# A change to a kernel

A Trainium2 kernel in raw Bass. Each change is traced through the code before it is run; then its result is given, and at the end why.

## The inputs

From the reference program:

~~~python
kernel_name = 'mk_dlrm_tower_d1_rec_r8_6b107f'
~~~

The reference program's inputs, by name, type and shape:

~~~text
r_dense_features: float32 [512, 128]
ids: int32 [512, 26]
tbl_0: float32 [125000, 128]
tbl_1: float32 [12500, 128]
tbl_2: float32 [1000, 128]
tbl_3: float32 [12500, 128]
tbl_4: float32 [1000, 128]
tbl_5: float32 [1250, 128]
tbl_6: float32 [1000, 128]
tbl_7: float32 [12500, 128]
tbl_8: float32 [1250, 128]
tbl_9: float32 [1250, 128]
tbl_10: float32 [12500, 128]
tbl_11: float32 [1250, 128]
tbl_12: float32 [1250, 128]
tbl_13: float32 [1000, 128]
tbl_14: float32 [1000, 128]
tbl_15: float32 [1250, 128]
tbl_16: float32 [1250, 128]
tbl_17: float32 [1000, 128]
tbl_18: float32 [1000, 128]
tbl_19: float32 [12500, 128]
tbl_20: float32 [1250, 128]
tbl_21: float32 [12500, 128]
tbl_22: float32 [12500, 128]
tbl_23: float32 [1000, 128]
tbl_24: float32 [1000, 128]
tbl_25: float32 [1250, 128]
W_top1: float32 [607, 512]
b_top1: float32 [512]
W_top2: float32 [512, 256]
b_top2: float32 [256]
W_top3: float32 [256, 1]
~~~

## The kernel

This version passes the check below.

~~~python
from contextlib import ExitStack
import numpy as np
import concourse.bass as bass
from concourse import mybir
F32 = mybir.dt.float32
F32R = mybir.dt.float32r
I32 = mybir.dt.int32
ALU = mybir.AluOpType
ACT = mybir.ActivationFunctionType
P = 128
BATCH, DIM, FIELDS = 512, 128, 26
TILES = BATCH // P
SLOTS = FIELDS + 1
HALF = (SLOTS - 1) // 2
H1, H2 = 512, 256
ONEHOT = [2, 4, 6, 13, 14, 17, 18, 23, 24]
GATHERED = [f for f in range(FIELDS) if f not in ONEHOT]
NOH = len(ONEHOT)
FIXED = 1 + NOH
OH_ROWS = 1000
OH_PART = 125
OH_CH = OH_ROWS // OH_PART
OH_HALF = OH_CH * DIM // 2
OH_SPLIT = BATCH // 2
DVE_CH = [OH_CH - 1 - j % 2 for j in range(NOH)]
GROUP = [3, 3, 3, 3, 3, 2]
GROUPS = len(GROUP)
TURN_BANKS = 3
GROUP_AT = [sum(GROUP[:i]) for i in range(GROUPS + 1)]
assert GROUP_AT[-1] == len(GATHERED) and GROUPS % TURN_BANKS == 0 and GROUPS <= NOH - 2 and SLOTS % 2 == 1
NEAR = SLOTS - HALF
ZCH = 3
ZF = SLOTS // ZCH
ZK = ZF * HALF
ETS = SLOTS + 1
BLK = 32
QUADS = P // BLK
NT1, NT2 = H1 // P, H2 // P
def slot_fields():
    return [0] + [1 + f for f in ONEHOT] + [1 + f for f in GATHERED]
def w1_pair_rows():
    of = slot_fields()
    rows = []
    for f in range(SLOTS):
        for step in range(1, HALF + 1):
            a, b = sorted((of[f], of[(f + step) % SLOTS]))
            if a == 0:
                rows.append(DIM + b - 1)
            else:
                i, j = a - 1, b - 1
                rows.append(DIM + FIELDS + i * FIELDS - i * (i + 1) // 2 + j - i - 1)
    return rows
def dlrm_tower(nc, ids, ids_oh, dense_t, oh_tables, tables, w1_pairs, w1_dense, w2, w3, b1, b2, ident, rows, out):
    ctx = ExitStack()
    with ctx:
        def sb(name, shape, dt=F32):
            return ctx.enter_context(nc.sbuf_tensor(name, shape, dt))
        def psum(name, shape):
            return ctx.enter_context(nc.psum_tensor(name, shape, F32))
        def sem(name):
            return ctx.enter_context(nc.semaphore(name))
        ids_sb = sb("ids_sb", [P, TILES * FIELDS], I32)
        ids_bc = sb("ids_bc", [OH_PART, NOH, BATCH], I32)
        ident_sb = sb("ident_sb", [P, P])
        rows_sb = sb("rows_sb", [OH_PART, 2 * OH_CH + 1])
        raw = sb("raw", [OH_PART, 2, OH_CH * DIM])
        hi = sb("hi", [OH_PART, 2, OH_CH, DIM], F32R)
        lo = sb("lo", [OH_PART, 2, OH_CH, DIM], F32R)
        onehot = sb("onehot", [OH_PART, 2, OH_CH, BATCH], F32R)
        dist = sb("dist", [OH_PART, BATCH])
        fixed = sb("fixed", [P, FIXED, BATCH])
        got = sb("got", [P, len(GATHERED), DIM])
        vecs = sb("vecs", [P, P, ETS])
        zfull = sb("zfull", [P, SLOTS + HALF, BLK])
        pairs = sb("pairs", [P, SLOTS, HALF])
        zt = sb("zt", [ZK, ZCH, P])
        w1p_sb = sb("w1p_sb", [ZK, ZCH, H1])
        w1d_sb = sb("w1d_sb", [P, 2, H1])
        w1s_sb = sb("w1s_sb", [P, H1])
        w2_sb = sb("w2_sb", [P, NT1, H2])
        w3_sb = sb("w3_sb", [P, NT2])
        b1_sb = sb("b1_sb", [P, NT1])
        b2_sb = sb("b2_sb", [P, NT2])
        h1 = sb("h1", [P, NT1, P])
        h2 = sb("h2", [P, NT2, BATCH])
        y_sb = sb("y_sb", [P, TILES])
        turn_ps = [psum(f"turn_ps{i}", [P, 512]) for i in range(TURN_BANKS)]
        gram_ps = psum("gram_ps", [P, BLK, BLK])
        zt_ps = psum("zt_ps", [P, 512])
        h1_ps = [psum(f"h1_ps{i}", [P, 512]) for i in range(2)]
        h2_at = [h1_ps[m][:, 0:P] for m in range(NT2)]
        def turn_bank(t, i):
            return zt_ps if isinstance(t, int) and t == 1 and i == 3 else turn_ps[i % TURN_BANKS]
        y_ps = zt_ps[:, ZCH * P:ZCH * P + TILES]
        ids_in = sem("ids_in")
        rows_in = sem("rows_in")
        bc_in = [sem(f"bc_in{j}") for j in range(NOH)]
        table_in = [sem(f"table_in{i}") for i in range(2)]
        table0_in = [sem(f"table0_in{i}") for i in range(2)]
        ident_in = sem("ident_in")
        dense_in = sem("dense_in")
        weights_in = sem("weights_in")
        gathered = [sem(f"gathered{i}") for i in range(GROUPS)]
        hi_ready = sem("hi_ready")
        lo_ready = sem("lo_ready")
        oh_dve = sem("oh_dve")
        dist_ready = sem("dist_ready")
        oh_act = sem("oh_act")
        looked_up = sem("looked_up")
        fixed_ready = sem("fixed_ready")
        last_fixed = sem("last_fixed")
        turned = sem("turned")
        vecs_fixed = sem("vecs_fixed")
        vecs_moved = sem("vecs_moved")
        gram_cleared = sem("gram_cleared")
        gram_done = sem("gram_done")
        z_ready = sem("z_ready")
        near_ready = sem("near_ready")
        pairs_ready = sem("pairs_ready")
        zt_done = sem("zt_done")
        zt_ready = sem("zt_ready")
        w1_summed = sem("w1_summed")
        h1_done = sem("h1_done")
        h1a_ready = sem("h1a_ready")
        h1b_ready = sem("h1b_ready")
        h2_done = sem("h2_done")
        h2_ready = sem("h2_ready")
        h2_far_ready = sem("h2_far_ready")
        y_done = sem("y_done")
        y_ready = sem("y_ready")
        out_done = sem("out_done")
        def walk(f0, f1):
            z = zfull[:]
            return bass.AP(z.tensor, z.offset + BLK + (BLK + 1) * f0, [z.ap[0], [BLK + 1, f1 - f0], [BLK, HALF]])
        block = ctx.enter_context(nc.Block())
        @block.sync
        def _(sp):
            sp.dma_start(ids_sb[:], ids).then_inc(ids_in, 16)
            sp.dma_start(rows_sb[:], rows).then_inc(rows_in, 16)
            for j in range(NOH):
                if j >= 2:
                    sp.wait_ge(lo_ready, j - 1)
                if j >= 1:
                    sp.dma_start(ids_bc[:, j, :], ids_oh[j:j + 1, :].to_broadcast([OH_PART, BATCH])).then_inc(bc_in[j], 16)
                    sp.dma_start(raw[:, j % 2, :], oh_tables[j]).then_inc(table_in[j % 2], 16)
                if j == 1:
                    sp.dma_start(ident_sb[:], ident).then_inc(ident_in, 16)
            sp.dma_start(fixed[:, 0, :], dense_t).then_inc(dense_in, 16)
            for there, here in ((w1p_sb, w1_pairs), (w1d_sb, w1_dense), (w2_sb, w2), (w3_sb, w3), (b1_sb, b1), (b2_sb, b2)):
                sp.dma_start(there[:], here).then_inc(weights_in, 16)
            sp.wait_ge(y_ready, 1)
            sp.dma_start(out, y_sb[:]).then_inc(out_done, 16)
            sp.wait_ge(out_done, 16)
        @block.gpsimd
        def _(pool):
            pool.wait_ge(ids_in, 16)
            for t in range(TILES):
                for i in range(GROUPS):
                    if t > 0:
                        pool.wait_ge(turned, GROUPS * (t - 1) + i + 1)
                    for k in range(GROUP_AT[i], GROUP_AT[i + 1]):
                        at = t * FIELDS + GATHERED[k]
                        nc.gpsimd.indirect_dma_start(
                            out=got[:, k, :], out_offset=None, in_=tables[k],
                            in_offset=bass.IndirectOffsetOnAxis(ap=ids_sb[:, at:at + 1], axis=0),
                        ).then_inc(gathered[i], 16)
        @block.scalar
        def _(act):
            act.dma_start(ids_bc[:, 0, :], ids_oh[0:1, :].to_broadcast([OH_PART, BATCH])).then_inc(bc_in[0], 16)
            for half in range(2):
                act.dma_start(raw[:, 0, half * OH_HALF:(half + 1) * OH_HALF],
                              oh_tables[0][:, half * OH_HALF:(half + 1) * OH_HALF]).then_inc(table0_in[half], 16)
            def look_up(j):
                if j < NOH:
                    if j > 0:
                        act.wait_ge(table_in[j % 2], 16 * ((j + 1) // 2))
                    if j >= 2:
                        act.wait_ge(looked_up, j - 1)
                    for half in range(2 if j == 0 else 1):
                        c0, c1 = (half * OH_CH // 2, (half + 1) * OH_CH // 2) if j == 0 else (0, OH_CH)
                        if j == 0:
                            act.wait_ge(table0_in[half], 16)
                        nc.scalar.activation(hi[:, j % 2, c0:c1].rearrange("p c d -> p (c d)"),
                                             raw[:, j % 2, c0 * DIM:c1 * DIM], ACT.Copy).then_inc(hi_ready, 1)
                    act.wait_ge(bc_in[j], 16)
                    act.wait_ge(rows_in, 16)
                    for c in range(DVE_CH[j], OH_CH):
                        n = sum(OH_CH - m for m in DVE_CH[:j]) + c - DVE_CH[j]
                        if n > 0:
                            act.wait_ge(oh_act, n)
                        nc.scalar.activation(dist[:], ids_bc[:, j, :], ACT.Square,
                                             bias=rows_sb[:, OH_CH + c:OH_CH + c + 1]).then_inc(dist_ready, 1)
                        act.wait_ge(dist_ready, n + 1)
                        nc.scalar.activation(onehot[:, j % 2, c, :], dist[:], ACT.Relu,
                                             bias=rows_sb[:, 2 * OH_CH:], scale=-1.0).then_inc(oh_act, 1)
                if j >= 1:
                    act.wait_ge(looked_up, j)
                    nc.scalar.activation(fixed[:, j, :], h1_ps[(j - 1) % 2][:, 0:BATCH],
                                         ACT.Copy).then_inc(fixed_ready, 1)
            def move_group(t, i):
                act.wait_ge(turned, GROUPS * t + i + 1)
                nc.scalar.activation(
                    vecs[:, :, FIXED + GROUP_AT[i]:FIXED + GROUP_AT[i + 1]].rearrange("d b s -> d s b"),
                    turn_bank(t, i)[:, 0:GROUP[i] * P].rearrange("d (s b) -> d s b", s=GROUP[i]),
                    ACT.Copy).then_inc(vecs_moved, 1)
            def move_fixed(t):
                nc.scalar.activation(vecs[:, :, 0:FIXED].rearrange("d b s -> d s b"),
                                     fixed[:, :, bass.ds(t * P, P)], ACT.Copy).then_inc(vecs_fixed, 1)
            def relu_h1a(t):
                act.wait_ge(h1_done, 2 * t + 1)
                for n in range(NT1 // 2):
                    nc.scalar.activation(h1[:, n, :], h1_ps[0][:, n * P:(n + 1) * P], ACT.Relu,
                                         bias=b1_sb[:, n:n + 1]).then_inc(h1a_ready, 1)
            def relu_h2(t):
                act.wait_ge(h2_done, NT2 * t + 1)
                nc.scalar.activation(h2[:, 0, bass.ds(t * P, P)], h2_at[0], ACT.Relu, bias=b2_sb[:, 0:1]).then_inc(h2_ready, 1)
            def near_pairs(t):
                act.wait_ge(z_ready, 2 * t + 1)
                nc.scalar.activation(pairs[:, 0:NEAR, :], walk(0, NEAR), ACT.Copy).then_inc(near_ready, 1)
            for j in range(NOH):
                look_up(j)
                if 2 <= j < GROUPS + 2:
                    move_group(0, j - 2)
            act.wait_ge(fixed_ready, NOH - 1)
            act.wait_ge(dense_in, 16)
            nc.scalar.activation(vecs[:, :, 0:NOH].rearrange("d b s -> d s b"), fixed[:, 0:NOH, 0:P],
                                 ACT.Copy).then_inc(vecs_fixed, 1)
            act.wait_ge(weights_in, 6 * 16)
            act.wait_ge(gram_done, 1)
            for i in range(4):
                move_group(1, i)
            near_pairs(0)
            act.wait_ge(looked_up, NOH + 1)
            nc.scalar.activation(fixed[:, NOH, OH_SPLIT:], h1_ps[NOH % 2][:, 0:BATCH - OH_SPLIT],
                                 ACT.Copy).then_inc(fixed_ready, 1)
            act.wait_ge(fixed_ready, NOH)
            act.wait_ge(last_fixed, 1)
            def rest_of(t):
                move_fixed(t)
                move_group(t, 4)
                relu_h1a(t - 1)
                move_group(t, 5)
                relu_h2(t - 1)
                near_pairs(t)
            with act.Fori(1, TILES - 1) as t:
                rest_of(t)
                act.wait_ge(gram_done, t + 1)
                for i in range(4):
                    move_group(t + 1, i)
            rest_of(TILES - 1)
            relu_h1a(TILES - 1)
            relu_h2(TILES - 1)
            act.wait_ge(y_done, 1)
            nc.scalar.activation(y_sb[:], y_ps, ACT.Copy).then_inc(y_ready, 1)
        @block.vector
        def _(dve):
            nc.vector.memset(gram_ps[:], 0.0).then_inc(gram_cleared, 1)
            for j in range(NOH):
                dve.wait_ge(bc_in[j], 16)
                dve.wait_ge(rows_in, 16)
                if j >= 2:
                    dve.wait_ge(looked_up, j - 1)
                for c in range(DVE_CH[j]):
                    nc.vector.tensor_scalar(onehot[:, j % 2, c, :], ids_bc[:, j, :], rows_sb[:, c:c + 1], None,
                                            ALU.is_equal).then_inc(oh_dve, 1)
                    if c == (3 if j > 0 else DVE_CH[0] - 1):
                        dve.wait_ge(hi_ready, j + 2)
                        nc.vector.tensor_tensor(lo[:, j % 2].rearrange("p c d -> p (c d)"), raw[:, j % 2, :],
                                                hi[:, j % 2].rearrange("p c d -> p (c d)"),
                                                ALU.subtract).then_inc(lo_ready, 1)
            dve.wait_ge(looked_up, NOH)
            last_sums = h1_ps[(NOH - 1) % 2]
            nc.vector.tensor_copy(vecs[:, :, NOH], last_sums[:, 0:P]).then_inc(vecs_fixed, 1)
            nc.vector.tensor_copy(fixed[:, NOH, P:OH_SPLIT], last_sums[:, P:OH_SPLIT]).then_inc(last_fixed, 1)
            dve.wait_ge(weights_in, 6 * 16)
            nc.vector.tensor_tensor(w1s_sb[:], w1d_sb[:, 0, :], w1d_sb[:, 1, :], ALU.add).then_inc(w1_summed, 1)
            def pair_products(t):
                later = not (isinstance(t, int) and t == 0)
                dve.wait_ge(gram_done, t + 1)
                if later:
                    dve.wait_ge(near_ready, t)
                    dve.wait_ge(pairs_ready, t)
                nc.vector.transpose(zfull[:, 0:SLOTS, :], gram_ps[:, :, 0:SLOTS].rearrange("q b g -> q g b")
                                    ).then_inc(z_ready, 1)
                nc.vector.transpose(zfull[:, SLOTS:, :], gram_ps[:, :, 0:HALF].rearrange("q b g -> q g b")
                                    ).then_inc(z_ready, 1)
                dve.wait_ge(z_ready, 2 * t + 2)
                if later:
                    dve.wait_ge(zt_done, t)
                nc.vector.tensor_copy(pairs[:, NEAR:, :], walk(NEAR, SLOTS)).then_inc(pairs_ready, 1)
            def zt_copy(t):
                dve.wait_ge(zt_done, t + 1)
                if not (isinstance(t, int) and t == 0):
                    dve.wait_ge(h1_done, 2 * t)
                nc.vector.tensor_copy(zt[:].rearrange("k c b -> k (c b)"), zt_ps[0:ZK, 0:ZCH * P]
                                      ).then_inc(zt_ready, 1)
            def relu_h1b(t):
                dve.wait_ge(h1_done, 2 * t + 2)
                if not (isinstance(t, int) and t == 0):
                    dve.wait_ge(h2_done, NT2 * t)
                for n in range(NT1 // 2, NT1):
                    m = n - NT1 // 2
                    nc.vector.tensor_scalar(h1[:, n, :], h1_ps[1][:, m * P:(m + 1) * P], b1_sb[:, n:n + 1], 0.0,
                                            ALU.add, ALU.max).then_inc(h1b_ready, 1)
            def relu_h2_far(t):
                dve.wait_ge(h2_done, NT2 * t + 2)
                nc.vector.tensor_scalar(h2[:, 1, bass.ds(t * P, P)], h2_at[1], b2_sb[:, 1:2], 0.0, ALU.add, ALU.max
                                        ).then_inc(h2_far_ready, 1)
            pair_products(0)
            zt_copy(0)
            relu_h1b(0)
            with dve.Fori(1, TILES - 1) as t:
                pair_products(t)
                relu_h2_far(t - 1)
                zt_copy(t)
                relu_h1b(t)
            pair_products(TILES - 1)
            relu_h2_far(TILES - 2)
            zt_copy(TILES - 1)
            relu_h1b(TILES - 1)
            relu_h2_far(TILES - 1)
        @block.tensor
        def _(pe):
            def look_up(j, bank, b0, b1):
                for c in range(OH_CH):
                    if c < DVE_CH[j]:
                        pe.wait_ge(oh_dve, sum(DVE_CH[:j]) + c + 1)
                    else:
                        pe.wait_ge(oh_act, sum(OH_CH - m for m in DVE_CH[:j]) + c - DVE_CH[j] + 1)
                    if c == 0:
                        pe.wait_ge(hi_ready, j + 2 if j > 0 else 1)
                    if j == 0 and c == OH_CH // 2:
                        pe.wait_ge(hi_ready, 2)
                    nc.tensor.matmul(bank[:, 0:b1 - b0], hi[:, j % 2, c, :], onehot[:, j % 2, c, b0:b1],
                                     start=(c == 0), stop=False)
                pe.wait_ge(lo_ready, j + 1)
                for c in range(OH_CH):
                    last = nc.tensor.matmul(bank[:, 0:b1 - b0], lo[:, j % 2, c, :], onehot[:, j % 2, c, b0:b1],
                                            start=False, stop=(c == OH_CH - 1))
                last.then_inc(looked_up, 1)
            def turn_group(t, i):
                pe.wait_ge(gathered[i], 16 * GROUP[i] * t + 16 * GROUP[i])
                if not (isinstance(t, int) and (t == 0 and i < TURN_BANKS or t == 1 and i == 3)):
                    pe.wait_ge(vecs_moved, GROUPS * t + i + 1 - TURN_BANKS)
                for k in range(GROUP[i]):
                    last = nc.tensor.transpose(turn_bank(t, i)[:, k * P:(k + 1) * P], got[:, GROUP_AT[i] + k, :],
                                               ident_sb[:])
                last.then_inc(turned, 1)
            def gram(t):
                pe.wait_ge(vecs_fixed, t + 2)
                pe.wait_ge(vecs_moved, GROUPS * t + GROUPS)
                if not (isinstance(t, int) and t == 0):
                    pe.wait_ge(z_ready, 2 * t)
                for b in range(BLK):
                    for j in range(QUADS):
                        v = vecs[:, BLK * j + b, 0:SLOTS]
                        last = nc.tensor.matmul(gram_ps[BLK * j:BLK * j + SLOTS, b, 0:SLOTS], v, v,
                                                start=True, stop=True)
                last.then_inc(gram_done, 1)
            def turn_pairs(t):
                pe.wait_ge(near_ready, t + 1)
                for c in range(ZCH):
                    if ZF * (c + 1) > NEAR >= ZF * c:
                        pe.wait_ge(pairs_ready, t + 1)
                    last = nc.tensor.transpose(zt_ps[0:ZK, c * P:(c + 1) * P],
                                               pairs[:, ZF * c:ZF * (c + 1), :].rearrange("b f s -> b (f s)"),
                                               ident_sb[:])
                last.then_inc(zt_done, 1)
            def layer1_dense(t):
                for n in range(NT1):
                    bank, col = h1_ps[n // 2], (n % 2) * P
                    nc.tensor.matmul(bank[:, col:col + P], w1s_sb[:, n * P:(n + 1) * P],
                                     fixed[:, 0, bass.ds(t * P, P)], start=(n % 2 == 0), stop=False,
                                     skip_group_check=True)
            def layer1_pairs(t, parts):
                pe.wait_ge(zt_ready, t + 1)
                for n in parts:
                    bank, col = h1_ps[n // 2], (n % 2) * P
                    for c in range(ZCH):
                        last = nc.tensor.matmul(bank[:, col:col + P], w1p_sb[:, c, n * P:(n + 1) * P], zt[:, c, :],
                                                start=False, stop=(c == ZCH - 1), skip_group_check=True)
                    if n % 2 == 1:
                        last.then_inc(h1_done, 1)
            def layer2(t):
                for m in range(NT2):
                    for n in range(NT1):
                        if m == 0 and n == 0:
                            pe.wait_ge(h1a_ready, NT1 // 2 * (t + 1))
                        if m == 0 and n >= NT1 // 2:
                            pe.wait_ge(h1b_ready, NT1 // 2 * t + n - NT1 // 2 + 1)
                        last = nc.tensor.matmul(h2_at[m], w2_sb[:, n, m * P:(m + 1) * P],
                                                h1[:, n, :], start=(n == 0), stop=(n == NT1 - 1))
                    last.then_inc(h2_done, 1)
            def banks_free(t):
                pe.wait_ge(h2_ready, t + 1)
                pe.wait_ge(h2_far_ready, t + 1)
            def layer3(t):
                for m in range(NT2):
                    pe.wait_ge(h2_far_ready if m else h2_ready, t + 1)
                    last = nc.tensor.matmul(y_ps[:, t:t + 1], h2[:, m, t * P:(t + 1) * P], w3_sb[:, m:m + 1],
                                            start=(m == 0), stop=(m == NT2 - 1))
                if t == TILES - 1:
                    last.then_inc(y_done, 1)
            early = {1: [(0, 0)], 2: [(0, 1)], 3: [(0, 2)], 4: [(0, 3)], 5: [(0, 4)], 6: [(0, 5), (1, 0)], 7: [(1, 1), (1, 2)]}
            for j in range(NOH - 1):
                if j >= 2:
                    pe.wait_ge(fixed_ready, j - 1)
                look_up(j, h1_ps[j % 2], 0, BATCH)
                if j == 0:
                    pe.wait_ge(ident_in, 16)
                for t, i in early.get(j, []):
                    turn_group(t, i)
            pe.wait_ge(fixed_ready, NOH - 2)
            look_up(NOH - 1, h1_ps[(NOH - 1) % 2], 0, OH_SPLIT)
            turn_group(1, 3)
            pe.wait_ge(gram_cleared, 1)
            gram(0)
            pe.wait_ge(fixed_ready, NOH - 1)
            look_up(NOH - 1, h1_ps[NOH % 2], OH_SPLIT, BATCH)
            pe.wait_ge(vecs_moved, GROUPS + 4)
            turn_pairs(0)
            pe.wait_ge(weights_in, 6 * 16)
            pe.wait_ge(w1_summed, 1)
            pe.wait_ge(fixed_ready, NOH)
            pe.wait_ge(last_fixed, 1)
            layer1_dense(0)
            with pe.Fori(1, TILES - 1) as t:
                turn_group(t, 4)
                layer1_pairs(t - 1, range(NT1 - 1))
                turn_group(t, 5)
                layer1_pairs(t - 1, [NT1 - 1])
                turn_group(t + 1, 0)
                gram(t)
                turn_group(t + 1, 1)
                layer2(t - 1)
                turn_group(t + 1, 2)
                turn_pairs(t)
                banks_free(t - 1)
                layer1_dense(t)
                turn_group(t + 1, 3)
            layer1_pairs(TILES - 2, range(NT1 - 2))
            turn_group(TILES - 1, 4)
            layer1_pairs(TILES - 2, [NT1 - 2])
            for t in range(TILES - 2):
                layer3(t)
            turn_group(TILES - 1, 5)
            layer1_pairs(TILES - 2, [NT1 - 1])
            gram(TILES - 1)
            layer2(TILES - 2)
            turn_pairs(TILES - 1)
            banks_free(TILES - 2)
            layer1_dense(TILES - 1)
            layer1_pairs(TILES - 1, range(NT1))
            layer3(TILES - 2)
            layer2(TILES - 1)
            layer3(TILES - 1)
def kernel(**inputs):
    import concourse.bacc as bacc
    from concourse.bass_utils import run_bass_kernel_spmd
    a = {k: np.asarray(v) for k, v in inputs.items()}
    ids = a["ids"]
    w1 = a["W_top1"]
    row_of = (OH_CH * np.arange(OH_PART)[:, None] + np.arange(OH_CH)[None, :]).astype(np.float32)
    rows = np.concatenate([row_of, -row_of, np.ones((OH_PART, 1), np.float32)], axis=1)
    arrays = {
        "ids": ids.reshape(P, TILES * FIELDS),
        "ids_oh": np.stack([ids[:, f].reshape(P, TILES).T.reshape(BATCH) for f in ONEHOT]),
        "dense_t": a["r_dense_features"].reshape(P, TILES, DIM).transpose(2, 1, 0).reshape(DIM, BATCH),
        "oh_tables": np.stack([a[f"tbl_{f}"].reshape(OH_PART, OH_CH * DIM) for f in ONEHOT]),
        "w1_pairs": w1[w1_pair_rows()].reshape(ZCH, ZK, H1).transpose(1, 0, 2),
        "w1_dense": np.stack([w1[:DIM], w1[-DIM:]], axis=1),
        "w2": a["W_top2"].reshape(NT1, P, H2).transpose(1, 0, 2),
        "w3": a["W_top3"].reshape(NT2, P).T,
        "b1": a["b_top1"].reshape(NT1, P).T,
        "b2": a["b_top2"].reshape(NT2, P).T,
        "ident": np.eye(P, dtype=np.float32),
        "rows": rows,
    }
    for f in GATHERED:
        arrays[f"tbl_{f}"] = a[f"tbl_{f}"]
    arrays = {k: np.ascontiguousarray(v) for k, v in arrays.items()}
    nc = bacc.Bacc("TRN2", target_bir_lowering=False, num_devices=1)
    d = {k: nc.dram_tensor(k, v.shape, mybir.dt.from_np(v.dtype), kind="ExternalInput").ap()
         for k, v in arrays.items()}
    y = nc.dram_tensor("y", (BATCH, 1), F32, kind="ExternalOutput").ap()
    dlrm_tower(nc, d["ids"], d["ids_oh"], d["dense_t"], [d["oh_tables"][j] for j in range(NOH)],
               [d[f"tbl_{f}"] for f in GATHERED], d["w1_pairs"], d["w1_dense"], d["w2"], d["w3"],
               d["b1"], d["b2"], d["ident"], d["rows"], y.rearrange("(p t) o -> p (t o)", t=TILES))
    r = run_bass_kernel_spmd(nc, [arrays], core_ids=[0])
    return r.results[0]["y"]
~~~

## The check

Each version is built for the chip and then run in the instruction-level simulator with its race detector on. The run must end, and the outputs must be finite and agree with the reference within bounds. A version can fail by a data race, a semaphore race, a deadlock, NaN or inf, wrong values, a read of memory that it has not written, or a refusal by the build. The simulator fills memory that was never written with NaN and refuses most reads of bytes that still belong to an earlier tile. The race detector takes semaphore waits and drains, with what follows from them, as order. Queue order serves between TensorE's matmuls and transposes, except in the row-tile case below; on another engine it does not order a compute instruction's write after an earlier compute instruction's read, whatever the distance. It also counts as data races, when nothing orders them, two engines on one PSUM bank and 32-partition quadrant, reads included; two matmuls from different row tiles of one tiling mode into one bank and quadrant; and two Pool instructions in which different Q7 cores both read or both write the same 16 partitions, the cores being counted from each operand's start partition. A wait on an engine's compute instruction covers its earlier compute instructions. Most reads of SBUF or PSUM bytes last written under another tensor's name are refused, padding included.

## Change 1, to the kernel above

~~~diff
--- before.py
+++ after.py
@@ -32,6 +32,7 @@
 ZCH = 3
 ZF = SLOTS // ZCH
 ZK = ZF * HALF
+AHEAD = ZF + HALF
 ETS = SLOTS + 1
 BLK = 32
 QUADS = P // BLK
@@ -119,6 +120,7 @@
         pairs_ready = sem("pairs_ready")
         zt_done = sem("zt_done")
         zt_ready = sem("zt_ready")
+        zt0_ready = sem("zt0_ready")
         w1_summed = sem("w1_summed")
         h1_done = sem("h1_done")
         h1a_ready = sem("h1a_ready")
@@ -129,6 +131,7 @@
         y_done = sem("y_done")
         y_ready = sem("y_ready")
         out_done = sem("out_done")
+        zt0_ps = turn_ps[0][0:ZK, 0:P]
         def walk(f0, f1):
             z = zfull[:]
             return bass.AP(z.tensor, z.offset + BLK + (BLK + 1) * f0, [z.ap[0], [BLK + 1, f1 - f0], [BLK, HALF]])
@@ -235,19 +238,26 @@
                                  ACT.Copy).then_inc(fixed_ready, 1)
             act.wait_ge(fixed_ready, NOH)
             act.wait_ge(last_fixed, 1)
-            def rest_of(t):
+            def between(t):
                 move_fixed(t)
                 move_group(t, 4)
                 relu_h1a(t - 1)
                 move_group(t, 5)
                 relu_h2(t - 1)
+            with act.Fori(1, TILES - 1) as t:
+                between(t)
                 near_pairs(t)
-            with act.Fori(1, TILES - 1) as t:
-                rest_of(t)
                 act.wait_ge(gram_done, t + 1)
                 for i in range(4):
                     move_group(t + 1, i)
-            rest_of(TILES - 1)
+            between(TILES - 1)
+            act.wait_ge(z_ready, 2 * (TILES - 1) + 1)
+            nc.scalar.activation(pairs[:, 0:ZF, :], walk(0, ZF), ACT.Copy).then_inc(near_ready, 1)
+            act.wait_ge(z_ready, 2 * (TILES - 1) + 2)
+            nc.scalar.activation(pairs[:, ZF:NEAR, :], walk(ZF, NEAR), ACT.Copy).then_inc(near_ready, 1)
+            act.wait_ge(zt_done, TILES)
+            act.wait_ge(h1_done, 2 * (TILES - 1))
+            nc.scalar.activation(zt[:, 0, :], zt0_ps, ACT.Copy).then_inc(zt0_ready, 1)
             relu_h1a(TILES - 1)
             relu_h2(TILES - 1)
             act.wait_ge(y_done, 1)
@@ -314,9 +324,19 @@
                 relu_h2_far(t - 1)
                 zt_copy(t)
                 relu_h1b(t)
-            pair_products(TILES - 1)
-            relu_h2_far(TILES - 2)
-            zt_copy(TILES - 1)
+            dve.wait_ge(gram_done, TILES)
+            dve.wait_ge(near_ready, TILES - 1)
+            dve.wait_ge(pairs_ready, TILES - 1)
+            for row, g0, g1 in ((0, 0, AHEAD), (AHEAD, AHEAD, SLOTS), (SLOTS, 0, HALF)):
+                if row == SLOTS:
+                    relu_h2_far(TILES - 2)
+                nc.vector.transpose(zfull[:, row:row + g1 - g0, :], gram_ps[:, :, g0:g1].rearrange("q b g -> q g b")
+                                    ).then_inc(z_ready, 1)
+            dve.wait_ge(z_ready, 2 * (TILES - 1) + 3)
+            dve.wait_ge(zt_done, TILES - 1)
+            nc.vector.tensor_copy(pairs[:, NEAR:, :], walk(NEAR, SLOTS)).then_inc(pairs_ready, 1)
+            dve.wait_ge(zt_done, TILES + 1)
+            nc.vector.tensor_copy(zt[:, 1:, :].rearrange("k c b -> k (c b)"), zt_ps[0:ZK, P:ZCH * P]).then_inc(zt_ready, 1)
             relu_h1b(TILES - 1)
             relu_h2_far(TILES - 1)
         @block.tensor
@@ -357,32 +377,32 @@
                         last = nc.tensor.matmul(gram_ps[BLK * j:BLK * j + SLOTS, b, 0:SLOTS], v, v,
                                                 start=True, stop=True)
                 last.then_inc(gram_done, 1)
-            def turn_pairs(t):
-                pe.wait_ge(near_ready, t + 1)
-                for c in range(ZCH):
+            def turn_pairs(t, c0=0):
+                pe.wait_ge(near_ready, t + 1 if c0 == 0 else t + 2)
+                for c in range(c0, ZCH):
                     if ZF * (c + 1) > NEAR >= ZF * c:
                         pe.wait_ge(pairs_ready, t + 1)
                     last = nc.tensor.transpose(zt_ps[0:ZK, c * P:(c + 1) * P],
                                                pairs[:, ZF * c:ZF * (c + 1), :].rearrange("b f s -> b (f s)"),
                                                ident_sb[:])
                 last.then_inc(zt_done, 1)
-            def layer1_dense(t):
-                for n in range(NT1):
+            def layer1_dense(t, parts=range(NT1)):
+                for n in parts:
                     bank, col = h1_ps[n // 2], (n % 2) * P
                     nc.tensor.matmul(bank[:, col:col + P], w1s_sb[:, n * P:(n + 1) * P],
                                      fixed[:, 0, bass.ds(t * P, P)], start=(n % 2 == 0), stop=False,
                                      skip_group_check=True)
-            def layer1_pairs(t, parts):
+            def layer1_pairs(t, parts, c0=0):
                 pe.wait_ge(zt_ready, t + 1)
                 for n in parts:
                     bank, col = h1_ps[n // 2], (n % 2) * P
-                    for c in range(ZCH):
+                    for c in range(c0, ZCH):
                         last = nc.tensor.matmul(bank[:, col:col + P], w1p_sb[:, c, n * P:(n + 1) * P], zt[:, c, :],
                                                 start=False, stop=(c == ZCH - 1), skip_group_check=True)
                     if n % 2 == 1:
                         last.then_inc(h1_done, 1)
-            def layer2(t):
-                for m in range(NT2):
+            def layer2(t, parts=range(NT2)):
+                for m in parts:
                     for n in range(NT1):
                         if m == 0 and n == 0:
                             pe.wait_ge(h1a_ready, NT1 // 2 * (t + 1))
@@ -435,23 +455,31 @@
                 layer2(t - 1)
                 turn_group(t + 1, 2)
                 turn_pairs(t)
+                turn_group(t + 1, 3)
                 banks_free(t - 1)
                 layer1_dense(t)
-                turn_group(t + 1, 3)
-            layer1_pairs(TILES - 2, range(NT1 - 2))
+            layer1_pairs(TILES - 2, range(NT1))
             turn_group(TILES - 1, 4)
-            layer1_pairs(TILES - 2, [NT1 - 2])
             for t in range(TILES - 2):
                 layer3(t)
             turn_group(TILES - 1, 5)
-            layer1_pairs(TILES - 2, [NT1 - 1])
+            layer2(TILES - 2, [0])
             gram(TILES - 1)
-            layer2(TILES - 2)
-            turn_pairs(TILES - 1)
-            banks_free(TILES - 2)
-            layer1_dense(TILES - 1)
-            layer1_pairs(TILES - 1, range(NT1))
+            layer2(TILES - 2, [1])
+            pe.wait_ge(h2_ready, TILES - 1)
+            layer1_dense(TILES - 1, range(NT1 // 2))
+            pe.wait_ge(near_ready, TILES)
+            nc.tensor.transpose(zt0_ps, pairs[:, 0:ZF, :].rearrange("b f s -> b (f s)"), ident_sb[:]).then_inc(zt_done, 1)
+            pe.wait_ge(h2_far_ready, TILES - 1)
+            layer1_dense(TILES - 1, range(NT1 // 2, NT1))
             layer3(TILES - 2)
+            turn_pairs(TILES - 1, 1)
+            pe.wait_ge(zt0_ready, 1)
+            for n in range(NT1):
+                bank, col = h1_ps[n // 2], (n % 2) * P
+                nc.tensor.matmul(bank[:, col:col + P], w1p_sb[:, 0, n * P:(n + 1) * P], zt[:, 0, :],
+                                 start=False, stop=False, skip_group_check=True)
+            layer1_pairs(TILES - 1, range(NT1), 1)
             layer2(TILES - 1)
             layer3(TILES - 1)
 def kernel(**inputs):
~~~

### Trace

1. Hunks in order.
- `AHEAD = ZF + HALF` = 22.
- New semaphore `zt0_ready`; `zt0_ps = turn_ps[0][0:ZK, 0:P]`, a view of an existing bank.
- ACT: `rest_of` becomes `between` without `near_pairs`. The last tile writes `pairs` in two parts, then copies `zt0_ps` to `zt[:, 0, :]`.
- DVE: last tile unrolled into three transposes, with `relu_h2_far(2)` before the third; then the `pairs` tail and a copy to `zt[:, 1:]`.
- PE helpers: `c0` and `parts` arguments.
- PE loop: `turn_group(t + 1, 3)` moves before `banks_free`.
- PE tail: reordered, with one transpose into `zt0_ps` and chunk 0 of layer 1 issued separately.

2. Constants: TILES=4, SLOTS=27, HALF=13, NEAR=14, ZF=9, ZK=117. `walk(f0, f1)` starts at 32+33·f0 with steps 33 and 32, so it reads row 1+f+s, column f. Does an early ACT read reach rows not yet transposed? `walk(0, 9)` ends at row 1+8+12=21, element 680, and the first transpose writes rows 0..21 (below 704). `walk(9, 14)` ends at row 26, element 845, and the second transpose ends before 864. `walk(14, 27)` ends at row 39, and DVE waits for all three. All three reads are covered.

3. `z_ready` after tiles 0..2 is 6; the last tile gives 7, 8 and 9. ACT waits 7, then 8; DVE waits `2 * (TILES - 1) + 3` = 9. The three transposes take g widths 22, 5 and 13, each with 32 columns b, so every block is 32x32 as in the tile-by-tile form. The third writes rows 27..39 from g 0..12. ACT's concurrent reads stop at row 26, so they are disjoint.

4. Can DVE overwrite `zfull` under tile 2's readers? It waits `near_ready` 3 (ACT's read) and `pairs_ready` 3 (its own). `gram_ps` was completed by `gram_done` 4. Tile 3 is the last, so no later gram overwrites it.

5. `pairs`: ACT writes fields 0..8 and 9..13 without waiting on `zt_done`. Are PE's tile 2 transposes finished reading? `z_ready` 7 follows `gram_done` 4, and `gram(3)` follows `turn_pairs(2)` on PE. The Trainium skill's TensorE page says MATMULs start and complete in program order, so the increment covers those reads. DVE's fields 14..26 wait `zt_done` 3.

6. `near_ready` goes 3, 4, 5, all from ACT. The separate transpose waits `TILES` = 4 and reads fields 0..8. `turn_pairs(3, 1)` waits t+2 = 5. For c=1, 18 > 14 >= 9, so it also waits `pairs_ready` 4 before reading 9..17; c=2 follows. Ordinary tiles keep t+1.

7. Bank `turn_ps[0]`: its last tenant is group (3,3). `gram(3)` waits `vecs_moved` 24, which covers `move_group(3, 3)`, and the new transpose is later on PE. Its shape is 128x117 to 117x128, fp32, fully written before ACT reads at `zt_done` 4. No later PE instruction touches this bank. The name is still turn_ps0's tensor, so the bytes read were written under it.

8. `zt_done` is 3 after tile 2, 4 after the separate transpose, 5 after `turn_pairs(3, 1)`. ACT waits 4; DVE waits `TILES + 1` = 5. The `h1_done` wait of `zt_copy` is gone on DVE: may it overwrite `zt[:, 1:]` while `layer1_pairs(2)` reads? The fifth `zt_done` comes after those matmuls on PE and covers them. ACT waits `h1_done` 6 explicitly before `zt[:, 0]`; that also orders it after DVE's `zt_copy(2)`, since those matmuls waited `zt_ready` 3.

9. `zt` readers: the chunk 0 matmuls wait `zt0_ready` 1. `layer1_pairs(3, ..., 1)` waits `zt_ready` 4, DVE's single new increment. It runs c=1,2 with stop at c=2 and gives `h1_done` 7, then 8. Every chunk is accumulated once.

10. Bank `zt_ps`: `layer3(0)`, `(1)` and `(2)` write columns 384.. after `zt_ready` 3, so `zt_copy(2)` has ended its read. `layer3(2)` is issued before `turn_pairs(3, 1)`, so DVE's read at `zt_done` 5 follows it. The next write, `layer3(3)`, follows `h2` of tile 3, which follows `relu_h1b(3)`, after that DVE copy through `zt_ready`. The y values sit outside columns 128..383; the skill's PSUM page says a start clears bits, not data.

11. Bank `h1_ps[0]`: `layer2(2, [0])` waits `h1a_ready` 6, so ACT's reads are finished, then gives `h2_done` 5. `layer1_dense(3, [0,1])` waits `h2_ready` 3. Bank `h1_ps[1]`: part [1] has no wait of its own, since the waits sit under m == 0; part [0] already waited `h1b_ready` 5 and 6, so DVE's reads are over. It gives `h2_done` 6, which `relu_h2_far(2)` awaits; dense n=2,3 wait `h2_far_ready` 3. Start is on n=0 and n=2, first in each bank; n=1 and n=3 overwrite cleared bits, and all pair chunks accumulate. ACT reads bank 0 at `h1_done` 7 while PE writes bank 1.

12. Cycle check in the tail. `layer2(2, [0])` now precedes `gram(3)` and needs `relu_h1a(2)`. ACT reaches it after `move_group(3, 4)`, `turned` 23, already issued on PE. Group 5 is also issued, `turned` 24, and ACT moves it before `relu_h2(2)`. `gram(3)` needs `vecs_fixed` 5 (two initial, then tiles 1, 2, 3) and 24 moved; both come without PE's later work. DVE's third transpose needs `h2_done` 6, issued before PE's first wait on tile 3 pairs. ACT's zt0 copy needs `near_ready` 4 served on PE, which needs only the first transpose. Nothing closes a loop.

13. PE loop: `turn_group(t + 1, 3)` waits `vecs_moved` 6(t+1)+1, at t=1: 13, at t=2: 19. ACT does that move after `near_pairs(t)` and `gram_done` t+1; `turn_group(t + 1, 0)` is already issued, and `relu_h2(t - 1)` has `layer2(t - 1)` ahead of it on PE. No dependence on `layer1_dense(t)` arises. The register t keeps the bank at `turn_ps[0]`, whose group 0 that wait frees.

14. Operand legality: ACT reads fp32 PSUM from partition 0 over 117 partitions; DVE copies 117x256 from PSUM to SBUF; both are permitted. One semaphore is added, with no memory growth.

15. Forecast: no fault met. The riskiest access is DVE's overwrite of `zt[:, 1:]` without an `h1_done` wait; `dve.wait_ge(zt_done, TILES + 1)` closes it through PE's completion order. The kernel should end with correct values.

Verdict before the run: it passes the check (chance of passing: 94 in 100).

### Result

The version passed the check.

## Why change 1 passed

A near version failed with a semaphore race:

~~~text
SemaphoreRace: DVE (I-729) increments semaphore 141:zt_ready from 4 to 5 and is not ordered after PE (I-1638)'s wait for it >= 4, which can be met by Activation (I-545) (incremented it to 4) and also by this update: on hardware the wait may pass after either.
~~~

From that version to this one:

~~~diff
--- before.py
+++ after.py
@@ -121,4 +121,5 @@
         zt_done = sem("zt_done")
         zt_ready = sem("zt_ready")
+        zt0_ready = sem("zt0_ready")
         w1_summed = sem("w1_summed")
         h1_done = sem("h1_done")
@@ -257,5 +258,5 @@
             act.wait_ge(zt_done, TILES)
             act.wait_ge(h1_done, 2 * (TILES - 1))
-            nc.scalar.activation(zt[:, 0, :], zt0_ps, ACT.Copy).then_inc(zt_ready, 1)
+            nc.scalar.activation(zt[:, 0, :], zt0_ps, ACT.Copy).then_inc(zt0_ready, 1)
             relu_h1a(TILES - 1)
             relu_h2(TILES - 1)
@@ -393,5 +394,5 @@
                                      skip_group_check=True)
             def layer1_pairs(t, parts, c0=0):
-                pe.wait_ge(zt_ready, t + 1 if c0 == 0 else t + 2)
+                pe.wait_ge(zt_ready, t + 1)
                 for n in parts:
                     bank, col = h1_ps[n // 2], (n % 2) * P
@@ -474,5 +475,5 @@
             layer3(TILES - 2)
             turn_pairs(TILES - 1, 1)
-            pe.wait_ge(zt_ready, TILES)
+            pe.wait_ge(zt0_ready, 1)
             for n in range(NT1):
                 bank, col = h1_ps[n // 2], (n % 2) * P
~~~

The easiest place to break is the split write of `zt`. For the last tile ACT writes `zt[:, 0, :]` after `act.wait_ge(zt_done, TILES)`, and DVE writes `zt[:, 1:, :]` after `dve.wait_ge(zt_done, TILES + 1)`. Nothing orders the two completions against each other.

In the near version both incremented `zt_ready`, from 3. PE waited for 4 before the chunk 0 matmuls and for 5 before the rest. The message names that wait: Activation (I-545) had met `>= 4`, and the DVE (I-729) increment could also meet it, so PE might read chunk 0 before ACT had written it.

Here ACT uses `zt0_ready` and PE waits `pe.wait_ge(zt0_ready, 1)`. DVE alone increments `zt_ready`, to 4, and `layer1_pairs` waits `t + 1` = 4. Each wait can be met by one producer only. The rule comes from the message.

The overwrites are also held: ACT waits `h1_done` 6, and the fifth `zt_done` comes on PE after tile 2's `layer1_pairs`, whose matmuls complete in program order by the Trainium skill's TensorE page.

The trace in hindsight. The forecast was right. Steps 8 and 9 decided it: one ACT increment of `zt0_ready`, one DVE increment taking `zt_ready` from 3 to 4, and the matching PE waits. The trace did not spell out that ACT and DVE are mutually unordered, so sharing one counter, with PE waiting for 4 before the chunk 0 matmuls, would be a race; the near run shows it. The pass settles for the checker the early `zfull` reads (steps 2 to 4), the reuse of `turn_ps[0]` (step 7), the dropped `h1_done` wait (step 8) and the tail's progress (step 12). Behaviour on a chip was not run.

To carry over. When one copy is split between two engines, check that each increment which a consumer's wait on a shared counter does not count is ordered after that wait or after the increments it counted; otherwise the counter does not say which half has landed.
